# A change to a kernel

A Trainium2 kernel in raw Bass. Each change is traced through the code before it is run; then its result is given, and at the end why.

## The kernel

This version passes the check below.

~~~python
from contextlib import ExitStack
import concourse.bass as bass
import numpy as np
from concourse import mybir
F32 = mybir.dt.float32
BF16 = mybir.dt.bfloat16
I32 = mybir.dt.int32
ALU = mybir.AluOpType
ACT = mybir.ActivationFunctionType
P = 128
SQ = 32
FG = 4
HOT = 5
HG = 3
PARTS = 3
RING = 2
ROW_UNITS = 8
HIDDEN = 512
def hots(t):
    return 3 if t == 0 else HOT
def schedule(t):
    order = "c0 c1 c2 c3 c4 c5 c6 h0 c7 d" if t == 0 else "c0 h0 c1 f c2 1 c3 h1 c4 2 c5 3 c6 d"
    return [(x[0], int(x[1:] or 0)) for x in order.split()]
def units(t, kind, n_fields):
    h = hots(t)
    if kind == "h":
        return [range(a, min(a + HG, h)) for a in range(0, h, HG)]
    return [range(a, min(a + FG, n_fields)) for a in range(h, n_fields, FG)]
def slot_order(table_rows):
    by_size = sorted(range(len(table_rows)), key=lambda f: (table_rows[f], f))
    hot = sorted(by_size[:HOT])
    return hot + [f for f in range(len(table_rows)) if f not in hot]
def pick_order(fields, n_dense):
    n = len(fields)
    half = n // 2
    def row(slot_a, slot_b):
        a, b = sorted((fields[slot_a], fields[slot_b]))
        return a * (n - 1) - a * (a - 1) // 2 + b - a - 1
    order = []
    for j in range(n - 1):
        for k in range(1, half + 1):
            order.append(row(j, j + k) if j + k < n else row(j + k - n, j + 1))
    order += [n * (n - 1) // 2 + d for d in range(n_dense)]
    rows = np.array(order).reshape(-1, P).T
    columns = np.arange(HIDDEN).reshape(P, -1).T.reshape(-1)
    return rows[:, :, None], columns[None, None, :]
def lay_out_ids(ids, fields):
    of_tile = ids[:, fields].reshape(-1, P, len(fields))
    gathered = of_tile.transpose(1, 0, 2).reshape(-1, P)
    looked_up = of_tile[:, :, :HOT].transpose(0, 2, 1).reshape(-1, P)
    return np.ascontiguousarray(np.concatenate([gathered, looked_up]), dtype=np.int32)
def first_rows(_, table_rows, fields):
    begin = np.concatenate([[0], np.cumsum(table_rows)])
    return np.tile(begin[fields], (P, 1)).astype(np.int32)
def dlrm_tower(nc, dense, ids, starts, table, table_rows, fields, w1, b1, w2, b2, w3, out):
    N = starts.shape[1]
    B = dense.shape[0]
    TILES = B // P
    D = table.shape[1]
    ND = dense.shape[1]
    H1, H2 = w1.shape[2], w2.shape[1]
    DC = D // P
    Q = P // SQ
    HALF = N // 2
    F1 = N * HALF
    FC = F1 // P
    C1 = H1 // P
    C2 = H2 // P
    V = table_rows[fields[0]]
    VC = -(-V // P)
    VP = V // VC
    VH = VC // 2
    LOADS = 2 * HOT
    assert N == SQ and DC == 2 and ND == HALF and H1 == HIDDEN and VP * VC == V and VC % 2 == 0
    assert all(table_rows[f] == V for f in fields[:HOT])
    uses = [(t, kind, k) for t in range(TILES) for kind, k in schedule(t) if kind in "ch"]
    use_no = {use: n for n, use in enumerate(uses)}
    cold = [(t, k) for t in range(TILES) for k in range(len(units(t, "c", N)))]
    cold_no = {unit: n for n, unit in enumerate(cold)}
    assert all(sorted(k for kind, k in schedule(t) if kind == x) == list(range(len(units(t, x, N))))
               for t in range(TILES) for x in "ch")
    def uses_before(t):
        return sum(1 for use in uses if use[0] < t)
    def landed_count(n):
        return 16 * sum(len(units(t, "c", N)[k]) for t, k in cold[n % ROW_UNITS:n + 1:ROW_UNITS])
    with ExitStack() as ctx:
        def sb(name, shape, dt=F32):
            return ctx.enter_context(nc.sbuf_tensor(name, shape, dt))
        def psum(name, shape):
            return ctx.enter_context(nc.psum_tensor(name, shape, F32))
        def sem(name):
            return ctx.enter_context(nc.semaphore(name))
        ids_all = sb("ids_all", [P, TILES, N], I32)
        starts_sb = sb("starts_sb", [P, N], I32)
        rows_all = sb("rows_all", [P, TILES, N], I32)
        rows = [sb(f"rows{r}", [P, FG, D]) for r in range(ROW_UNITS)]
        turned = sb("turned", [P, DC, P, N])
        squares = sb("squares", [P, N * N])
        picked = sb("picked", [P, F1])
        dense_sb = sb("dense_sb", [P, TILES, ND])
        feats = sb("feats", [P, FC, P])
        hid1 = sb("hid1", [P, C1, P])
        hid2 = sb("hid2", [P, C2, P])
        y_row = [sb(f"y_row{u}", [1, P]) for u in range(2)]
        w1_sb = sb("w1_sb", [P, FC, H1])
        w2_sb = sb("w2_sb", [P, C1, H2])
        b1_sb = sb("b1_sb", [P, C1])
        ends = sb("ends", [2 * C2, P])
        ends_sb = sb("ends_sb", [P, 2 * C2])
        b2_sb = ends_sb[:, 0:C2]
        w3_sb = ends_sb[:, C2:2 * C2]
        ident = sb("ident", [P, P])
        loaded = [sb(f"loaded{u}", [VP, VH, D]) for u in range(2)]
        parts = sb("parts", [VP, PARTS, HOT, VC, D], BF16)
        hot_ids = [sb(f"hot_ids{u}", [VP, HOT, P], I32) for u in range(2)]
        one_hot = sb("one_hot", [VP, VC, HOT, P], BF16)
        row_int = sb("row_int", [VP, VC], I32)
        row_no = sb("row_no", [VP, VC])
        ring_ps = [psum(f"ring_ps{k}", [P, DC, FG, P]) for k in range(RING)]
        dots_ps = psum("dots_ps", [P, SQ, N])
        feat_ps = psum("feat_ps", [P, FC, P])
        hid1_ps = feat_ps
        hid2_ps = psum("hid2_ps", [P, FC, P])
        y_ps = hid2_ps[0:1, C2, :]
        last_feat_ps = [ring_ps[0][:, b, :, :] for b in range(2)]
        last_hid1_ps = [ring_ps[1][:, b, 0, :] for b in range(2)]
        last_hid1_ps += [dots_ps[:, b * HALF:b * HALF + FG, :].rearrange("p g f -> p (g f)") for b in range(2)]
        last_hid2_ps = [bank[:, 0, :] for bank in last_feat_ps]
        ids_landed = [sem("first_ids_landed"), sem("ids_landed")]
        rows_known = sem("rows_known")
        weights_landed = sem("weights_landed")
        ends_landed = sem("ends_landed")
        ends_turned = sem("ends_turned")
        ends_moved = sem("ends_moved")
        dense_landed = sem("dense_landed")
        ident_zero = sem("ident_zero")
        ident_ready = sem("ident_ready")
        row_ints_made = sem("row_ints_made")
        row_nos_made = sem("row_nos_made")
        table_landed = [sem(f"table_landed{u}") for u in range(2)]
        parts_made_act = sem("parts_made_act")
        parts_made_dve = sem("parts_made_dve")
        hot_ids_landed = [sem(f"hot_ids_landed{u}") for u in range(2)]
        one_hot_made = sem("one_hot_made")
        rows_landed = [sem(f"rows_landed{r}") for r in range(ROW_UNITS)]
        ring_ready = sem("ring_ready")
        ring_moved = [sem("ring_moved_dve"), sem("ring_moved_act")]
        dots_ready = sem("dots_ready")
        squared = sem("squared")
        pairs_picked = [sem("pairs_picked_act"), sem("pairs_picked_dve")]
        dense_put = sem("dense_put")
        feat_ready = sem("feat_ready")
        feat_moved = sem("feat_moved")
        last_feat_moved = sem("last_feat_moved")
        hid1_ready = sem("hid1_ready")
        hid1_moved = sem("hid1_moved")
        hid2_ready = sem("hid2_ready")
        hid2_moved = sem("hid2_moved")
        y_ready = sem("y_ready")
        y_moved = sem("y_moved")
        y_stored = [sem(f"y_stored{u}") for u in range(2)]
        hot_parts = [(t, k) for t in range(TILES) for k in range(len(units(t, "h", N)))]
        def made_by(t, k):
            return hot_parts.index((t, k)) + 1
        def table_of(j):
            first = sum(table_rows[:fields[j // 2]])
            rows_of = table[first:first + V, :].rearrange("(p c) d -> p c d", c=VC)
            return rows_of[:, j % 2 * VH:(j % 2 + 1) * VH, :]
        def part(k, j):
            return parts[:, k, j // 2, j % 2 * VH:(j % 2 + 1) * VH, :]
        def split_after(t, kind, k):
            if kind != "c":
                return []
            n = cold_no[t, k]
            return [n] if n < LOADS else []
        def pick(copy, half):
            j, end = ((0, HALF - 1), (HALF - 1, N - 1))[half]
            flat = squares[:]
            pairs = bass.AP(flat.tensor, flat.offset + (N + 1) * j + 1, [list(flat.ap[0]), [N + 1, end - j], [1, HALF]])
            return copy(picked[:, j * HALF:end * HALF].rearrange("p (j k) -> p j k", k=HALF), pairs)
        block = ctx.enter_context(nc.Block())
        n_rows = P * TILES * N // P
        ids_cold = ids[0:n_rows, :].rearrange("(p a) b -> p (a b)", p=P).rearrange("p (t f) -> p t f", f=N)
        ids_hot = ids[n_rows:, :].rearrange("(t h) s -> t (h s)", h=HOT)
        @block.sync
        def _(sp):
            def load_hot_ids(t):
                sp.dma_start(hot_ids[t % 2][:].rearrange("p h s -> p (h s)"),
                             ids_hot[t:t + 1, :].to_broadcast([VP, HOT * P])).then_inc(hot_ids_landed[t % 2], 16)
            def load_table(j):
                if j > 1:
                    sp.wait_ge(parts_made_dve, 2 * (j - 1))
                sp.dma_start(loaded[j % 2][:], table_of(j)).then_inc(table_landed[j % 2], 16)
            sp.dma_start(ids_all[:, 0:1, :], ids_cold[:, 0:1, :]).then_inc(ids_landed[0], 16)
            sp.dma_start(starts_sb[:], starts).then_inc(ids_landed[0], 16)
            sp.dma_start(ids_all[:, 1:, :], ids_cold[:, 1:, :]).then_inc(ids_landed[1], 16)
            for j in range(2):
                load_table(j)
            for t in range(2):
                load_hot_ids(t)
            for j in range(2, 6):
                load_table(j)
            with nc.allow_non_contiguous_dma(reason="a bias column for each partition, a few hundred elements"):
                sp.dma_start(ends[0:C2, :], b2.rearrange("(c p) -> c p", p=P)).then_inc(ends_landed, 16)
                sp.dma_start(ends[C2:2 * C2, :], w3.rearrange("(c p) a -> c (p a)", p=P)).then_inc(ends_landed, 16)
                sp.dma_start(b1_sb[:], b1.rearrange("(p c) -> p c", c=C1)).then_inc(weights_landed, 16)
            sp.dma_start(w1_sb[:], w1).then_inc(weights_landed, 16)
            sp.dma_start(w2_sb[:], w2.rearrange("(p c) n -> p c n", c=C1)).then_inc(weights_landed, 16)
            sp.dma_start(dense_sb[:], dense.rearrange("(t p) d -> p t d", p=P)).then_inc(dense_landed, 16)
            for j in range(6, LOADS):
                load_table(j)
            for t in range(TILES):
                if t + 2 < TILES:
                    sp.wait_ge(one_hot_made, made_by(t, len(units(t, "h", N)) - 1))
                    load_hot_ids(t + 2)
                if t:
                    sp.wait_ge(y_moved, t)
                    sp.dma_start(out[(t - 1) * P:t * P, :].rearrange("b a -> a b"), y_row[(t - 1) % 2][:]).then_inc(y_stored[(t - 1) % 2], 16)
            sp.wait_ge(y_moved, TILES)
            sp.dma_start(out[(TILES - 1) * P:, :].rearrange("b a -> a b"), y_row[(TILES - 1) % 2][:]).then_inc(y_stored[(TILES - 1) % 2], 16)
            for u in range(2):
                sp.wait_ge(y_stored[u], 16 * (TILES // 2))
        @block.gpsimd
        def _(pool):
            pool.memset(ident[:], 0.0).then_inc(ident_zero, 1)
            pool.wait_ge(ident_zero, 1)
            pool.affine_select(out=ident[:], in_=ident[:], compare_op=ALU.not_equal, fill=1.0, base=0,
                               pattern=[[-1, P]], channel_multiplier=1).then_inc(ident_ready, 1)
            pool.iota(row_int[:], [[1, VC]], base=0, channel_multiplier=VC).then_inc(row_ints_made, 1)
            for n, (t, k) in enumerate(cold):
                if k == 0 and t < 2:
                    pool.wait_ge(rows_known, t + 1)
                if n >= ROW_UNITS:
                    before = cold[n - ROW_UNITS]
                    pool.wait_ge(ring_ready, DC * (use_no[before[0], "c", before[1]] + 1))
                for a, f in enumerate(units(t, "c", N)[k]):
                    pool.indirect_dma_start(
                        rows[n % ROW_UNITS][:, a, :], None, table,
                        bass.IndirectOffsetOnAxis(ap=rows_all[:, t, f:f + 1], axis=0),
                    ).then_inc(rows_landed[n % ROW_UNITS], 16)
        @block.tensor
        def _(pe):
            def ring_free(use, c):
                if use >= RING:
                    pe.wait_ge(ring_moved[c], use + 1 - RING)
            def turn(t, k):
                use, n = use_no[t, "c", k], cold_no[t, k]
                pe.wait_ge(rows_landed[n % ROW_UNITS], landed_count(n))
                for c in range(DC):
                    ring_free(use, c)
                    for a in range(len(units(t, "c", N)[k])):
                        last = pe.transpose(ring_ps[use % RING][:, c, a, :], rows[n % ROW_UNITS][:, a, c * P:(c + 1) * P], ident[:])
                    last.then_inc(ring_ready, 1)
            def look_up(t, k):
                use = use_no[t, "h", k]
                pe.wait_ge(one_hot_made, made_by(t, k))
                if t < 2:
                    pe.wait_ge(parts_made_dve, 4 * (units(t, "h", N)[k][-1] + 1))
                for c in range(DC):
                    ring_free(use, c)
                    for a, h in enumerate(units(t, "h", N)[k]):
                        for v in range(VC):
                            for x in range(PARTS):
                                last = pe.matmul(ring_ps[use % RING][:, c, a, :], parts[:, x, h, v, c * P:(c + 1) * P],
                                                 one_hot[:, v, h, :], start=(v == 0 and x == 0),
                                                 stop=(v == VC - 1 and x == PARTS - 1))
                    last.then_inc(ring_ready, 1)
            def dots(t):
                for moved in ring_moved:
                    pe.wait_ge(moved, uses_before(t + 1))
                if t:
                    pe.wait_ge(squared, 2 * t)
                for g in range(SQ):
                    for c in range(DC):
                        for q in range(Q):
                            x = turned[:, c, g * Q + q, :]
                            last = pe.matmul(dots_ps[q * SQ:(q + 1) * SQ, g, :], x, x, start=(c == 0), stop=(c == DC - 1))
                last.then_inc(dots_ready, 1)
            def feature(n):
                for half in pairs_picked:
                    pe.wait_ge(half, n + 1)
                pe.wait_ge(dense_put, n + 1)
                if n:
                    pe.wait_ge(hid1_moved, n * C1)
                for c in range(FC):
                    last = pe.transpose(feat_ps[:, c, :], picked[:, c * P:(c + 1) * P], ident[:])
                last.then_inc(feat_ready, 1)
            def layer1(n):
                if n == 0:
                    pe.wait_ge(weights_landed, 48)
                pe.wait_ge(feat_moved, n + 1)
                for m in range(C1):
                    for c in range(FC):
                        last = pe.matmul(hid1_ps[:, m, :], w1_sb[:, c, m * P:(m + 1) * P], feats[:, c, :],
                                         start=(c == 0), stop=(c == FC - 1))
                last.then_inc(hid1_ready, 1)
            def layer2(n):
                pe.wait_ge(hid1_moved, n * C1 + C1)
                if n:
                    pe.wait_ge(y_moved, n)
                for m in range(C2):
                    for c in range(C1):
                        last = pe.matmul(hid2_ps[:, m, :], w2_sb[:, c, m * P:(m + 1) * P], hid1[:, c, :],
                                         start=(c == 0), stop=(c == C1 - 1))
                last.then_inc(hid2_ready, 1)
            def layer3(n):
                pe.wait_ge(hid2_moved, n * C2 + C2)
                for c in range(C2):
                    last = pe.matmul(y_ps, w3_sb[:, c:c + 1], hid2[:, c, :], start=(c == 0), stop=(c == C2 - 1))
                last.then_inc(y_ready, 1)
            def last_tower(n):
                half = FC // 2
                pe.wait_ge(pairs_picked[0], n + 1)
                for c in range(FC):
                    if c == 1:
                        pe.wait_ge(pairs_picked[1], n + 1)
                        pe.wait_ge(dense_put, n + 1)
                    last = pe.transpose(last_feat_ps[c // half][:, c % half, :], picked[:, c * P:(c + 1) * P], ident[:])
                    if c % half == half - 1:
                        last.then_inc(feat_ready, 1)
                for h in range(2):
                    pe.wait_ge((feat_moved, last_feat_moved)[h], (n + 1, 1)[h])
                    for m in range(C1):
                        for c in range(h * half, (h + 1) * half):
                            last = pe.matmul(last_hid1_ps[m], w1_sb[:, c, m * P:(m + 1) * P], feats[:, c, :],
                                             start=(c == 0), stop=(c == FC - 1))
                        if h:
                            last.then_inc(hid1_ready, 1)
                for c in range(C1):
                    pe.wait_ge(hid1_moved, n * C1 + c + 1)
                    for m in range(C2):
                        last = pe.matmul(last_hid2_ps[m], w2_sb[:, c, m * P:(m + 1) * P], hid1[:, c, :],
                                         start=(c == 0), stop=(c == C1 - 1))
                        if c == C1 - 1:
                            last.then_inc(hid2_ready, 1)
                pe.wait_ge(y_moved, n)
                layer3(n)
            pe.wait_ge(ident_ready, 1)
            for t in range(TILES):
                for kind, k in schedule(t):
                    if kind == "c":
                        turn(t, k)
                    elif kind == "h":
                        look_up(t, k)
                    elif kind == "f":
                        feature(t - 1)
                    elif kind == "1":
                        layer1(t - 1)
                    elif kind == "2":
                        layer2(t - 1)
                    elif kind == "3":
                        layer3(t - 1)
                    else:
                        dots(t)
                if t == 0:
                    pe.wait_ge(ends_landed, 32)
                    pe.transpose(hid2_ps[:, 0, 0:2 * C2], ends[:], ident[0:2 * C2, 0:2 * C2]).then_inc(ends_turned, 1)
            last_tower(TILES - 1)
        def move_turned(eng, copy, c, t, kind, k):
            use, slots = use_no[t, kind, k], units(t, kind, N)[k]
            eng.wait_ge(ring_ready, DC * use + (1 + c))
            copy(turned[:, c, :, slots[0]:slots[-1] + 1],
                 ring_ps[use % RING][:, c, 0:len(slots), :].rearrange("p f s -> p s f")).then_inc(ring_moved[c], 1)
        @block.vector
        def _(dve):
            def make_one_hot(t, k):
                h = units(t, "h", N)[k]
                dve.wait_ge(hot_ids_landed[t % 2], 16 * (t // 2 + 1))
                for v in range(VC):
                    last = dve.tensor_scalar(one_hot[:, v, h[0]:h[-1] + 1, :], hot_ids[t % 2][:, h[0]:h[-1] + 1, :],
                                             row_no[:, v:v + 1], None, ALU.is_equal)
                last.then_inc(one_hot_made, 1)
            def split(j):
                dve.wait_ge(parts_made_act, 2 * j + 1)
                dve.tensor_tensor(loaded[j % 2][:], loaded[j % 2][:], part(0, j), ALU.subtract).then_inc(parts_made_dve, 1)
                dve.wait_ge(parts_made_act, 2 * j + 2)
                dve.tensor_tensor(part(2, j), loaded[j % 2][:], part(1, j), ALU.subtract).then_inc(parts_made_dve, 1)
            def square(t):
                dve.wait_ge(dots_ready, t + 1)
                if t:
                    dve.wait_ge(pairs_picked[0], t)
                    dve.wait_ge(pairs_picked[1], t)
                for rows_j in (slice(0, HALF), slice(HALF, N)):
                    dve.transpose(squares[:, rows_j.start * N:rows_j.stop * N].rearrange("p (j i) -> p j i", i=N),
                                  dots_ps[:, :, rows_j].rearrange("p s j -> p j s")).then_inc(squared, 1)
                if t:
                    dve.wait_ge(feat_ready, t)
                else:
                    dve.wait_ge(dense_landed, 16)
                dve.tensor_copy(picked[:, F1 - ND:], dense_sb[:, t, :]).then_inc(dense_put, 1)
                dve.wait_ge(squared, 2 * t + 2)
                pick(dve.tensor_copy, 1).then_inc(pairs_picked[1], 1)
            def move_y(n):
                dve.wait_ge(y_ready, n + 1)
                if n > 1:
                    dve.wait_ge(y_stored[n % 2], 16 * (n // 2))
                dve.tensor_copy(y_row[n % 2][:].rearrange("a (g q) -> a q g", q=Q),
                                y_ps.rearrange("a (q g) -> a q g", q=Q)).then_inc(y_moved, 1)
            def starts_of(n):
                return starts_sb[:].rearrange("p (a f) -> p a f", a=1).to_broadcast([P, n, N])
            dve.wait_ge(ids_landed[0], 32)
            dve.tensor_tensor(rows_all[:, 0:1, :], ids_all[:, 0:1, :], starts_of(1), ALU.add).then_inc(rows_known, 1)
            dve.wait_ge(ids_landed[1], 16)
            dve.tensor_tensor(rows_all[:, 1:, :], ids_all[:, 1:, :], starts_of(TILES - 1), ALU.add).then_inc(rows_known, 1)
            dve.wait_ge(row_ints_made, 1)
            dve.tensor_copy(row_no[:], row_int[:]).then_inc(row_nos_made, 1)
            dve.wait_ge(row_nos_made, 1)
            make_one_hot(0, 0)
            for t in range(TILES):
                if t == 1:
                    make_one_hot(1, 1)
                for kind, k in schedule(t):
                    if kind in "ch":
                        move_turned(dve, dve.tensor_copy, 0, t, kind, k)
                        for j in split_after(t, kind, k):
                            split(j)
                    if kind == "h" and t + 1 < TILES and not (t == 0 and k):
                        dve.wait_ge(ring_ready, DC * use_no[t, "h", k] + DC)
                        make_one_hot(t + 1, k)
                    if kind == "3":
                        move_y(t - 1)
                    if kind == "d":
                        square(t)
            n = TILES - 1
            dve.wait_ge(feat_ready, TILES + 1)
            dve.tensor_copy(feats[:, FC // 2:, :], last_feat_ps[1][:, 0:FC // 2, :]).then_inc(last_feat_moved, 1)
            dve.wait_ge(hid2_ready, TILES + 1)
            dve.tensor_scalar(hid2[:, 1, :], last_hid2_ps[1], b2_sb[:, 1:2], 0.0, ALU.add, ALU.max).then_inc(hid2_moved, 1)
            move_y(n)
        @block.scalar
        def _(act):
            def split(j):
                act.wait_ge(table_landed[j % 2], 16 * (j // 2 + 1))
                act.copy(part(0, j), loaded[j % 2][:]).then_inc(parts_made_act, 1)
                act.wait_ge(parts_made_dve, 2 * j + 1)
                act.copy(part(1, j), loaded[j % 2][:]).then_inc(parts_made_act, 1)
            def pick_first(t):
                act.wait_ge(squared, 2 * t + 2)
                if t:
                    act.wait_ge(feat_ready, t)
                pick(act.copy, 0).then_inc(pairs_picked[0], 1)
            def move_feature(n):
                act.wait_ge(feat_ready, n + 1)
                act.copy(feats[:], feat_ps[:]).then_inc(feat_moved, 1)
            def relu1(n):
                act.wait_ge(hid1_ready, n + 1)
                for m in range(C1):
                    act.activation(hid1[:, m, :], hid1_ps[:, m, :], ACT.Relu, bias=b1_sb[:, m:m + 1]).then_inc(hid1_moved, 1)
            def relu2(n):
                act.wait_ge(hid2_ready, n + 1)
                for m in range(C2):
                    act.activation(hid2[:, m, :], hid2_ps[:, m, :], ACT.Relu, bias=b2_sb[:, m:m + 1]).then_inc(hid2_moved, 1)
            for t in range(TILES):
                for kind, k in schedule(t):
                    if kind in "ch":
                        move_turned(act, act.copy, 1, t, kind, k)
                        for j in split_after(t, kind, k):
                            split(j)
                    elif kind == "f":
                        move_feature(t - 1)
                    elif kind == "1":
                        if t == 1:
                            act.wait_ge(weights_landed, 48)
                        relu1(t - 1)
                    elif kind == "2":
                        relu2(t - 1)
                    elif kind == "d":
                        pick_first(t)
                if t == 0:
                    act.wait_ge(ends_turned, 1)
                    act.copy(ends_sb[:], hid2_ps[:, 0, 0:2 * C2]).then_inc(ends_moved, 1)
                    act.wait_ge(ends_moved, 1)
            n = TILES - 1
            act.wait_ge(feat_ready, TILES)
            act.copy(feats[:, 0:FC // 2, :], last_feat_ps[0][:, 0:FC // 2, :]).then_inc(feat_moved, 1)
            for m in range(C1):
                act.wait_ge(hid1_ready, TILES + m)
                act.activation(hid1[:, m, :], last_hid1_ps[m], ACT.Relu, bias=b1_sb[:, m:m + 1]).then_inc(hid1_moved, 1)
            act.wait_ge(hid2_ready, TILES)
            act.activation(hid2[:, 0, :], last_hid2_ps[0], ACT.Relu, bias=b2_sb[:, 0:1]).then_inc(hid2_moved, 1)
def kernel(**inputs):
    import numpy as _np
    import concourse.bacc as _bacc
    from concourse import mybir as _mybir
    from concourse.bass_utils import run_bass_kernel_spmd as _run
    nc = _bacc.Bacc("TRN2", target_bir_lowering=False, num_devices=1)
    n_tables = sum(name.startswith("tbl_") for name in inputs)
    laid = {name: _np.ascontiguousarray(a) for name, a in inputs.items()}
    tables = [laid.pop(f"tbl_{f}") for f in range(n_tables)]
    table_rows = [a.shape[0] for a in tables]
    fields = slot_order(table_rows)
    laid["table"] = _np.concatenate(tables, axis=0)
    laid["ids"] = _np.ascontiguousarray(lay_out_ids(laid["ids"], fields))
    laid["starts"] = _np.ascontiguousarray(first_rows(laid["ids"].shape[1], table_rows, fields))
    n_samples, n_dense = laid["dense_ctx"].shape
    laid["dense_ctx"] = _np.ascontiguousarray(
        laid["dense_ctx"].reshape(n_samples // P, SQ, P // SQ, n_dense).transpose(0, 2, 1, 3).reshape(n_samples, n_dense))
    laid["W_top1"] = _np.ascontiguousarray(laid["W_top1"][pick_order(fields, n_dense)])
    arrays = {f"in_{name}": a for name, a in laid.items()}
    arg = {
        name: nc.dram_tensor(f"in_{name}", a.shape, _mybir.dt.from_np(a.dtype), kind="ExternalInput").ap()
        for name, a in laid.items()
    }
    out = nc.dram_tensor("out_0", (n_samples, 1), _mybir.dt.float32, kind="ExternalOutput").ap()
    dlrm_tower(nc, arg["dense_ctx"], arg["ids"], arg["starts"], arg["table"], table_rows, fields,
               arg["W_top1"], arg["b_top1"], arg["W_top2"], arg["b_top2"], arg["W_top3"], out)
    r = _run(nc, [arrays], core_ids=[0])
    return r.results[0]["out_0"]
~~~

## The check

Each version is built for the chip and then run in the instruction-level simulator with its race detector on. The run must end, and the outputs must be finite and agree with the reference within bounds. A version can fail by a data race, a semaphore race, a deadlock, NaN or inf, wrong values, a read of memory that it has not written, or a refusal by the build. The simulator fills memory that was never written with NaN and refuses most reads of bytes that still belong to an earlier tile.

## Change 1, to the kernel above

~~~diff
--- before.py
+++ after.py
@@ -12,20 +12,38 @@
 FG = 4
 HOT = 5
 HG = 3
+LOADED = 3
 PARTS = 3
 RING = 2
-ROW_UNITS = 8
+UNITS = 8
 HIDDEN = 512
 def hots(t):
     return 3 if t == 0 else HOT
-def schedule(t):
-    order = "c0 c1 c2 c3 c4 c5 c6 h0 c7 d" if t == 0 else "c0 h0 c1 f c2 1 c3 h1 c4 2 c5 3 c6 d"
+def schedule(t, n_tiles):
+    if t == 0:
+        order = "c0 c1 c2 c3 c4 c5 l0 l1 l2 c6 c7"
+    elif t == 1:
+        order = "d0 l0 d1 d2 l1 d3 d4 l2 d5 d6 l3 d7 l4 c0 c1 f c2 c3 c4 c5 c6 c7 1"
+    elif t < n_tiles:
+        order = "d0 l0 d1 d2 l1 d3 d4 2 l2 d5 d6 l3 3 d7 l4 c0 c1 f c2 c3 c4 c5 c6 c7 1"
+    else:
+        order = "d0 d1 d2 2 d3 d4 d5 3 d6 d7"
     return [(x[0], int(x[1:] or 0)) for x in order.split()]
 def units(t, kind, n_fields):
     h = hots(t)
     if kind == "h":
         return [range(a, min(a + HG, h)) for a in range(0, h, HG)]
-    return [range(a, min(a + FG, n_fields)) for a in range(h, n_fields, FG)]
+    n = n_fields - h
+    sizes = [n // UNITS + (k < n % UNITS) for k in range(UNITS)]
+    return [range(h + sum(sizes[:k]), h + sum(sizes[:k + 1])) for k in range(UNITS)]
+def ring_uses(t, n_tiles, n_fields):
+    for kind, k in schedule(t, n_tiles):
+        if kind == "c":
+            yield "c", k
+        if kind == "l":
+            for u, slots in enumerate(units(t, "h", n_fields)):
+                if k == slots[-1]:
+                    yield "h", u
 def slot_order(table_rows):
     by_size = sorted(range(len(table_rows)), key=lambda f: (table_rows[f], f))
     hot = sorted(by_size[:HOT])
@@ -71,18 +89,19 @@
     VP = V // VC
     VH = VC // 2
     LOADS = 2 * HOT
+    DG = SQ // 8
     assert N == SQ and DC == 2 and ND == HALF and H1 == HIDDEN and VP * VC == V and VC % 2 == 0
     assert all(table_rows[f] == V for f in fields[:HOT])
-    uses = [(t, kind, k) for t in range(TILES) for kind, k in schedule(t) if kind in "ch"]
+    uses = [(t, kind, k) for t in range(TILES) for kind, k in ring_uses(t, TILES, N)]
     use_no = {use: n for n, use in enumerate(uses)}
     cold = [(t, k) for t in range(TILES) for k in range(len(units(t, "c", N)))]
     cold_no = {unit: n for n, unit in enumerate(cold)}
-    assert all(sorted(k for kind, k in schedule(t) if kind == x) == list(range(len(units(t, x, N))))
-               for t in range(TILES) for x in "ch")
+    assert all(max(map(len, units(t, "c", N))) <= FG for t in range(TILES))
+    USES = UNITS + -(-HOT // HG)
     def uses_before(t):
         return sum(1 for use in uses if use[0] < t)
     def landed_count(n):
-        return 16 * sum(len(units(t, "c", N)[k]) for t, k in cold[n % ROW_UNITS:n + 1:ROW_UNITS])
+        return 16 * sum(len(units(t, "c", N)[k]) for t, k in cold[n % UNITS:n + 1:UNITS])
     with ExitStack() as ctx:
         def sb(name, shape, dt=F32):
             return ctx.enter_context(nc.sbuf_tensor(name, shape, dt))
@@ -93,7 +112,7 @@
         ids_all = sb("ids_all", [P, TILES, N], I32)
         starts_sb = sb("starts_sb", [P, N], I32)
         rows_all = sb("rows_all", [P, TILES, N], I32)
-        rows = [sb(f"rows{r}", [P, FG, D]) for r in range(ROW_UNITS)]
+        rows = [sb(f"rows{r}", [P, FG, D]) for r in range(UNITS)]
         turned = sb("turned", [P, DC, P, N])
         squares = sb("squares", [P, N * N])
         picked = sb("picked", [P, F1])
@@ -110,7 +129,7 @@
         b2_sb = ends_sb[:, 0:C2]
         w3_sb = ends_sb[:, C2:2 * C2]
         ident = sb("ident", [P, P])
-        loaded = [sb(f"loaded{u}", [VP, VH, D]) for u in range(2)]
+        loaded = [sb(f"loaded{u}", [VP, VH, D]) for u in range(LOADED)]
         parts = sb("parts", [VP, PARTS, HOT, VC, D], BF16)
         hot_ids = [sb(f"hot_ids{u}", [VP, HOT, P], I32) for u in range(2)]
         one_hot = sb("one_hot", [VP, VC, HOT, P], BF16)
@@ -137,12 +156,12 @@
         ident_ready = sem("ident_ready")
         row_ints_made = sem("row_ints_made")
         row_nos_made = sem("row_nos_made")
-        table_landed = [sem(f"table_landed{u}") for u in range(2)]
+        table_landed = [sem(f"table_landed{u}") for u in range(LOADED)]
         parts_made_act = sem("parts_made_act")
         parts_made_dve = sem("parts_made_dve")
         hot_ids_landed = [sem(f"hot_ids_landed{u}") for u in range(2)]
         one_hot_made = sem("one_hot_made")
-        rows_landed = [sem(f"rows_landed{r}") for r in range(ROW_UNITS)]
+        rows_landed = [sem(f"rows_landed{r}") for r in range(UNITS)]
         ring_ready = sem("ring_ready")
         ring_moved = [sem("ring_moved_dve"), sem("ring_moved_act")]
         dots_ready = sem("dots_ready")
@@ -168,11 +187,9 @@
             return rows_of[:, j % 2 * VH:(j % 2 + 1) * VH, :]
         def part(k, j):
             return parts[:, k, j // 2, j % 2 * VH:(j % 2 + 1) * VH, :]
-        def split_after(t, kind, k):
-            if kind != "c":
-                return []
-            n = cold_no[t, k]
-            return [n] if n < LOADS else []
+        def split_after(t, k):
+            n = cold_no[t, k] + 1
+            return [n] if n < UNITS else range(n, LOADS) if n == UNITS else []
         def pick(copy, half):
             j, end = ((0, HALF - 1), (HALF - 1, N - 1))[half]
             flat = squares[:]
@@ -188,27 +205,28 @@
                 sp.dma_start(hot_ids[t % 2][:].rearrange("p h s -> p (h s)"),
                              ids_hot[t:t + 1, :].to_broadcast([VP, HOT * P])).then_inc(hot_ids_landed[t % 2], 16)
             def load_table(j):
-                if j > 1:
-                    sp.wait_ge(parts_made_dve, 2 * (j - 1))
-                sp.dma_start(loaded[j % 2][:], table_of(j)).then_inc(table_landed[j % 2], 16)
+                if j >= LOADED:
+                    sp.wait_ge(parts_made_dve, 2 * (j + 1 - LOADED))
+                sp.dma_start(loaded[j % LOADED][:], table_of(j)).then_inc(table_landed[j % LOADED], 16)
             sp.dma_start(ids_all[:, 0:1, :], ids_cold[:, 0:1, :]).then_inc(ids_landed[0], 16)
             sp.dma_start(starts_sb[:], starts).then_inc(ids_landed[0], 16)
+            load_table(0)
+            load_table(1)
+            load_hot_ids(0)
+            load_table(2)
             sp.dma_start(ids_all[:, 1:, :], ids_cold[:, 1:, :]).then_inc(ids_landed[1], 16)
-            for j in range(2):
+            for j in range(3, 6):
                 load_table(j)
-            for t in range(2):
-                load_hot_ids(t)
-            for j in range(2, 6):
+            load_hot_ids(1)
+            for j in range(6, LOADS):
                 load_table(j)
             with nc.allow_non_contiguous_dma(reason="a bias column for each partition, a few hundred elements"):
                 sp.dma_start(ends[0:C2, :], b2.rearrange("(c p) -> c p", p=P)).then_inc(ends_landed, 16)
                 sp.dma_start(ends[C2:2 * C2, :], w3.rearrange("(c p) a -> c (p a)", p=P)).then_inc(ends_landed, 16)
                 sp.dma_start(b1_sb[:], b1.rearrange("(p c) -> p c", c=C1)).then_inc(weights_landed, 16)
+            sp.dma_start(dense_sb[:], dense.rearrange("(t p) d -> p t d", p=P)).then_inc(dense_landed, 16)
             sp.dma_start(w1_sb[:], w1).then_inc(weights_landed, 16)
             sp.dma_start(w2_sb[:], w2.rearrange("(p c) n -> p c n", c=C1)).then_inc(weights_landed, 16)
-            sp.dma_start(dense_sb[:], dense.rearrange("(t p) d -> p t d", p=P)).then_inc(dense_landed, 16)
-            for j in range(6, LOADS):
-                load_table(j)
             for t in range(TILES):
                 if t + 2 < TILES:
                     sp.wait_ge(one_hot_made, made_by(t, len(units(t, "h", N)) - 1))
@@ -230,81 +248,88 @@
             for n, (t, k) in enumerate(cold):
                 if k == 0 and t < 2:
                     pool.wait_ge(rows_known, t + 1)
-                if n >= ROW_UNITS:
-                    before = cold[n - ROW_UNITS]
+                if n >= UNITS:
+                    before = cold[n - UNITS]
                     pool.wait_ge(ring_ready, DC * (use_no[before[0], "c", before[1]] + 1))
                 for a, f in enumerate(units(t, "c", N)[k]):
                     pool.indirect_dma_start(
-                        rows[n % ROW_UNITS][:, a, :], None, table,
+                        rows[n % UNITS][:, a, :], None, table,
                         bass.IndirectOffsetOnAxis(ap=rows_all[:, t, f:f + 1], axis=0),
-                    ).then_inc(rows_landed[n % ROW_UNITS], 16)
+                    ).then_inc(rows_landed[n % UNITS], 16)
         @block.tensor
         def _(pe):
-            def ring_free(use, c):
+            def at(count, step, t, i):
+                return count if i is None else i * step + (count - t * step)
+            def ring_free(use, c, t, i):
                 if use >= RING:
-                    pe.wait_ge(ring_moved[c], use + 1 - RING)
-            def turn(t, k):
-                use, n = use_no[t, "c", k], cold_no[t, k]
-                pe.wait_ge(rows_landed[n % ROW_UNITS], landed_count(n))
+                    pe.wait_ge(ring_moved[c], at(use + 1 - RING, USES, t, i))
+            def turn(k, t, i):
+                use, slots = use_no[t, "c", k], units(t, "c", N)[k]
+                pe.wait_ge(rows_landed[k], at(landed_count(cold_no[t, k]), 16 * len(slots), t, i))
                 for c in range(DC):
-                    ring_free(use, c)
-                    for a in range(len(units(t, "c", N)[k])):
-                        last = pe.transpose(ring_ps[use % RING][:, c, a, :], rows[n % ROW_UNITS][:, a, c * P:(c + 1) * P], ident[:])
+                    ring_free(use, c, t, i)
+                    for a in range(len(slots)):
+                        last = pe.transpose(ring_ps[use % RING][:, c, a, :], rows[k][:, a, c * P:(c + 1) * P], ident[:])
                     last.then_inc(ring_ready, 1)
-            def look_up(t, k):
-                use = use_no[t, "h", k]
-                pe.wait_ge(one_hot_made, made_by(t, k))
+            def look_up(h, t, i):
+                u = h // HG
+                use, slots = use_no[t, "h", u], units(t, "h", N)[u]
+                if h == slots[0]:
+                    pe.wait_ge(one_hot_made, at(made_by(t, u), len(units(t, "h", N)), t, i))
                 if t < 2:
-                    pe.wait_ge(parts_made_dve, 4 * (units(t, "h", N)[k][-1] + 1))
+                    pe.wait_ge(parts_made_dve, 4 * h + 4)
                 for c in range(DC):
-                    ring_free(use, c)
-                    for a, h in enumerate(units(t, "h", N)[k]):
-                        for v in range(VC):
-                            for x in range(PARTS):
-                                last = pe.matmul(ring_ps[use % RING][:, c, a, :], parts[:, x, h, v, c * P:(c + 1) * P],
-                                                 one_hot[:, v, h, :], start=(v == 0 and x == 0),
-                                                 stop=(v == VC - 1 and x == PARTS - 1))
-                    last.then_inc(ring_ready, 1)
-            def dots(t):
-                for moved in ring_moved:
-                    pe.wait_ge(moved, uses_before(t + 1))
-                if t:
-                    pe.wait_ge(squared, 2 * t)
-                for g in range(SQ):
+                    if h == slots[0]:
+                        ring_free(use, c, t, i)
+                    for v in range(VC):
+                        for x in range(PARTS):
+                            last = pe.matmul(ring_ps[use % RING][:, c, h - slots[0], :], parts[:, x, h, v, c * P:(c + 1) * P],
+                                             one_hot[:, v, h, :], start=(v == 0 and x == 0),
+                                             stop=(v == VC - 1 and x == PARTS - 1))
+                    if h == slots[-1]:
+                        last.then_inc(ring_ready, 1)
+            def dots(k, t, i):
+                if k == 0:
+                    for moved in ring_moved:
+                        pe.wait_ge(moved, at(uses_before(t), USES, t, i))
+                    if t > 1:
+                        pe.wait_ge(squared, at(2 * (t - 1), 2, t, i))
+                for g in range(k * DG, (k + 1) * DG):
                     for c in range(DC):
                         for q in range(Q):
                             x = turned[:, c, g * Q + q, :]
                             last = pe.matmul(dots_ps[q * SQ:(q + 1) * SQ, g, :], x, x, start=(c == 0), stop=(c == DC - 1))
-                last.then_inc(dots_ready, 1)
-            def feature(n):
+                if (k + 1) * DG == SQ:
+                    last.then_inc(dots_ready, 1)
+            def feature(t, i):
                 for half in pairs_picked:
-                    pe.wait_ge(half, n + 1)
-                pe.wait_ge(dense_put, n + 1)
-                if n:
-                    pe.wait_ge(hid1_moved, n * C1)
+                    pe.wait_ge(half, at(t, 1, t, i))
+                pe.wait_ge(dense_put, at(t, 1, t, i))
+                if t > 1:
+                    pe.wait_ge(hid1_moved, at((t - 1) * C1, C1, t, i))
                 for c in range(FC):
                     last = pe.transpose(feat_ps[:, c, :], picked[:, c * P:(c + 1) * P], ident[:])
                 last.then_inc(feat_ready, 1)
-            def layer1(n):
-                if n == 0:
+            def layer1(t, i):
+                if t == 1:
                     pe.wait_ge(weights_landed, 48)
-                pe.wait_ge(feat_moved, n + 1)
+                pe.wait_ge(feat_moved, at(t, 1, t, i))
                 for m in range(C1):
                     for c in range(FC):
                         last = pe.matmul(hid1_ps[:, m, :], w1_sb[:, c, m * P:(m + 1) * P], feats[:, c, :],
                                          start=(c == 0), stop=(c == FC - 1))
                 last.then_inc(hid1_ready, 1)
-            def layer2(n):
-                pe.wait_ge(hid1_moved, n * C1 + C1)
-                if n:
-                    pe.wait_ge(y_moved, n)
+            def layer2(t, i):
+                pe.wait_ge(hid1_moved, at((t - 1) * C1, C1, t, i))
+                if t > 2:
+                    pe.wait_ge(y_moved, at(t - 2, 1, t, i))
                 for m in range(C2):
                     for c in range(C1):
                         last = pe.matmul(hid2_ps[:, m, :], w2_sb[:, c, m * P:(m + 1) * P], hid1[:, c, :],
                                          start=(c == 0), stop=(c == C1 - 1))
                 last.then_inc(hid2_ready, 1)
-            def layer3(n):
-                pe.wait_ge(hid2_moved, n * C2 + C2)
+            def layer3(t, i):
+                pe.wait_ge(hid2_moved, at((t - 1) * C2, C2, t, i))
                 for c in range(C2):
                     last = pe.matmul(y_ps, w3_sb[:, c:c + 1], hid2[:, c, :], start=(c == 0), stop=(c == C2 - 1))
                 last.then_inc(y_ready, 1)
@@ -334,31 +359,37 @@
                         if c == C1 - 1:
                             last.then_inc(hid2_ready, 1)
                 pe.wait_ge(y_moved, n)
-                layer3(n)
+                layer3(n + 2, None)
             pe.wait_ge(ident_ready, 1)
-            for t in range(TILES):
-                for kind, k in schedule(t):
+            def period(t, i=None):
+                for kind, k in schedule(t, TILES):
                     if kind == "c":
-                        turn(t, k)
-                    elif kind == "h":
-                        look_up(t, k)
+                        turn(k, t, i)
+                    elif kind == "l":
+                        look_up(k, t, i)
+                    elif kind == "d":
+                        dots(k, t, i)
                     elif kind == "f":
-                        feature(t - 1)
+                        feature(t, i)
                     elif kind == "1":
-                        layer1(t - 1)
+                        layer1(t, i)
                     elif kind == "2":
-                        layer2(t - 1)
-                    elif kind == "3":
-                        layer3(t - 1)
+                        layer2(t, i)
                     else:
-                        dots(t)
-                if t == 0:
-                    pe.wait_ge(ends_landed, 32)
-                    pe.transpose(hid2_ps[:, 0, 0:2 * C2], ends[:], ident[0:2 * C2, 0:2 * C2]).then_inc(ends_turned, 1)
+                        layer3(t, i)
+            period(0)
+            pe.wait_ge(ends_landed, 32)
+            pe.transpose(hid2_ps[:, 0, 0:2 * C2], ends[:], ident[0:2 * C2, 0:2 * C2]).then_inc(ends_turned, 1)
+            period(1)
+            with pe.Fori(2, TILES) as i:
+                period(2, i)
+            period(TILES)
             last_tower(TILES - 1)
         def move_turned(eng, copy, c, t, kind, k):
             use, slots = use_no[t, kind, k], units(t, kind, N)[k]
             eng.wait_ge(ring_ready, DC * use + (1 + c))
+            if t and kind == "h" and k == 0:
+                eng.wait_ge(dots_ready, t)
             copy(turned[:, c, :, slots[0]:slots[-1] + 1],
                  ring_ps[use % RING][:, c, 0:len(slots), :].rearrange("p f s -> p s f")).then_inc(ring_moved[c], 1)
         @block.vector
@@ -372,9 +403,9 @@
                 last.then_inc(one_hot_made, 1)
             def split(j):
                 dve.wait_ge(parts_made_act, 2 * j + 1)
-                dve.tensor_tensor(loaded[j % 2][:], loaded[j % 2][:], part(0, j), ALU.subtract).then_inc(parts_made_dve, 1)
+                dve.tensor_tensor(loaded[j % LOADED][:], loaded[j % LOADED][:], part(0, j), ALU.subtract).then_inc(parts_made_dve, 1)
                 dve.wait_ge(parts_made_act, 2 * j + 2)
-                dve.tensor_tensor(part(2, j), loaded[j % 2][:], part(1, j), ALU.subtract).then_inc(parts_made_dve, 1)
+                dve.tensor_tensor(part(2, j), loaded[j % LOADED][:], part(1, j), ALU.subtract).then_inc(parts_made_dve, 1)
             def square(t):
                 dve.wait_ge(dots_ready, t + 1)
                 if t:
@@ -406,21 +437,27 @@
             dve.tensor_copy(row_no[:], row_int[:]).then_inc(row_nos_made, 1)
             dve.wait_ge(row_nos_made, 1)
             make_one_hot(0, 0)
+            make_one_hot(1, 1)
+            split(0)
             for t in range(TILES):
-                if t == 1:
-                    make_one_hot(1, 1)
-                for kind, k in schedule(t):
-                    if kind in "ch":
-                        move_turned(dve, dve.tensor_copy, 0, t, kind, k)
-                        for j in split_after(t, kind, k):
+                for kind, k in ring_uses(t, TILES, N):
+                    if kind == "h" and k == 0:
+                        if t > 1:
+                            move_y(t - 2)
+                        if t + 1 < TILES:
+                            dve.wait_ge(ring_ready, DC * use_no[t, "h", k] + DC)
+                            make_one_hot(t + 1, k)
+                    move_turned(dve, dve.tensor_copy, 0, t, kind, k)
+                    if kind == "h" and k == 0 and t:
+                        square(t - 1)
+                    if kind == "c":
+                        for j in split_after(t, k):
                             split(j)
-                    if kind == "h" and t + 1 < TILES and not (t == 0 and k):
-                        dve.wait_ge(ring_ready, DC * use_no[t, "h", k] + DC)
-                        make_one_hot(t + 1, k)
-                    if kind == "3":
-                        move_y(t - 1)
-                    if kind == "d":
-                        square(t)
+                    if kind == "c" and k == 1 and 0 < t < TILES - 1:
+                        dve.wait_ge(ring_ready, DC * use_no[t, "h", 1] + DC)
+                        make_one_hot(t + 1, 1)
+            move_y(TILES - 2)
+            square(TILES - 1)
             n = TILES - 1
             dve.wait_ge(feat_ready, TILES + 1)
             dve.tensor_copy(feats[:, FC // 2:, :], last_feat_ps[1][:, 0:FC // 2, :]).then_inc(last_feat_moved, 1)
@@ -430,10 +467,10 @@
         @block.scalar
         def _(act):
             def split(j):
-                act.wait_ge(table_landed[j % 2], 16 * (j // 2 + 1))
-                act.copy(part(0, j), loaded[j % 2][:]).then_inc(parts_made_act, 1)
+                act.wait_ge(table_landed[j % LOADED], 16 * (j // LOADED + 1))
+                act.copy(part(0, j), loaded[j % LOADED][:]).then_inc(parts_made_act, 1)
                 act.wait_ge(parts_made_dve, 2 * j + 1)
-                act.copy(part(1, j), loaded[j % 2][:]).then_inc(parts_made_act, 1)
+                act.copy(part(1, j), loaded[j % LOADED][:]).then_inc(parts_made_act, 1)
             def pick_first(t):
                 act.wait_ge(squared, 2 * t + 2)
                 if t:
@@ -450,26 +487,29 @@
                 act.wait_ge(hid2_ready, n + 1)
                 for m in range(C2):
                     act.activation(hid2[:, m, :], hid2_ps[:, m, :], ACT.Relu, bias=b2_sb[:, m:m + 1]).then_inc(hid2_moved, 1)
+            split(0)
             for t in range(TILES):
-                for kind, k in schedule(t):
-                    if kind in "ch":
-                        move_turned(act, act.copy, 1, t, kind, k)
-                        for j in split_after(t, kind, k):
+                if t > 1:
+                    relu2(t - 2)
+                for kind, k in ring_uses(t, TILES, N):
+                    move_turned(act, act.copy, 1, t, kind, k)
+                    if kind == "h" and k == 0 and t:
+                        pick_first(t - 1)
+                    if kind == "c":
+                        for j in split_after(t, k):
                             split(j)
-                    elif kind == "f":
+                    if kind == "c" and k == 1 and t:
                         move_feature(t - 1)
-                    elif kind == "1":
-                        if t == 1:
-                            act.wait_ge(weights_landed, 48)
-                        relu1(t - 1)
-                    elif kind == "2":
-                        relu2(t - 1)
-                    elif kind == "d":
-                        pick_first(t)
                 if t == 0:
                     act.wait_ge(ends_turned, 1)
                     act.copy(ends_sb[:], hid2_ps[:, 0, 0:2 * C2]).then_inc(ends_moved, 1)
                     act.wait_ge(ends_moved, 1)
+                else:
+                    if t == 1:
+                        act.wait_ge(weights_landed, 48)
+                    relu1(t - 1)
+            relu2(TILES - 2)
+            pick_first(TILES - 1)
             n = TILES - 1
             act.wait_ge(feat_ready, TILES)
             act.copy(feats[:, 0:FC // 2, :], last_feat_ps[0][:, 0:FC // 2, :]).then_inc(feat_moved, 1)
~~~

### Trace

1. The diff, in order.
 - Constants: `LOADED = 3`, and `UNITS = 8` replaces `ROW_UNITS`.
 - `schedule` takes `n_tiles`, splits `h` into `l0..l4` and `d` into `d0..d7`, and moves the dots of tile t-1 into period t.
 - `units` spreads the cold slots over 8 units. `ring_uses` is new.
 - `DG` and `USES` are new, and the asserts change.
 - `loaded` and `table_landed` grow to three. `split_after` shifts by one.
 - `sync`: the load order and the wait in `load_table` change. `load_hot_ids(0)` and `load_hot_ids(1)` move apart.
 - `gpsimd`: a rename only.
 - `tensor`: waits go through `at`, and periods 2..TILES-1 sit in `pe.Fori`.
 - `move_turned` gains a `dots_ready` wait.
 - `vector`: `make_one_hot(1, 1)` and `split(0)` come before the tile loop, and `square` and `move_y` move.
 - `scalar`: `split(0)` comes before the loop, and the relus, picks and moves shift.

2. Unit sizes. For t=0, n=29 gives 4,4,4,4,4,3,3,3. For t>=1, n=27 gives 4,4,4,3,3,3,3,3. The maximum is 4 = `FG`, so `rows` and `ring_ps` hold every unit and the new assert holds.

3. Ring numbering. Tile 0 has c0..c5, h0, c6, c7, which is 9 uses (0..8). Tile 1 has h0 at l2, h1 at l4 and c0..c7, which is uses 9..18. Tile 2 is 19..28. `USES` = 8 + 2 = 10, which is even, so one traced body of `Fori` keeps `use % RING`. The row buffer is `n % 8 = k`, so `rows[k]` is right too.

4. Loop waits. `at(count, step, 2, i)` gives count + (i-2)*step. For c0 the count at t=2 is 16*(4+4+4)=192 with step 64, and at i=3 it is 256 = 16*16, which matches `landed_count`. `made_by(2,0)` = 4 with step 2 gives 6 at i=3, as the list does. `squared` is 2 at i=2 and 4 at i=3, covering `square(0)` and `square(1)`. The formulas agree.

5. Is `one_hot_made` still in the order that `made_by` assumes? `make_one_hot(0, 0)` gives 1, then `make_one_hot(1, 1)` gives 2, then `make_one_hot(1, 0)` gives 3. `made_by(1,0)` is 2, so `look_up(0)` of period 1 could pass its own wait before slots 0..2 are rewritten. However, d0 of period 1 comes earlier on PE and waits `ring_moved[0] >= 9`. The ninth increment comes from DVE moves issued after `make_one_hot(1, 0)`, on a queue the Trainium skill's PSUM page calls strict FIFO. That earlier wait covers the read.

6. What does the early `make_one_hot(1, 1)` need? It runs `dve.wait_ge(hot_ids_landed[t % 2], 16 * (t // 2 + 1))`, which is `hot_ids_landed[1] >= 16`. Only `load_hot_ids` with an odd t increments that semaphore, and the first such call is `load_hot_ids(1)`.

7. Where does SP issue it? SP's new order is ids tile 0, starts, `load_table(0)`, `load_table(1)`, `load_hot_ids(0)`, `load_table(2)`, ids rest, `for j in range(3, 6): load_table(j)`, then `load_hot_ids(1)`.
 - For j=0,1,2 the condition `j >= LOADED` is false, so there is no wait.
 - For j=3 the line `sp.wait_ge(parts_made_dve, 2 * (j + 1 - LOADED))` waits for 2*(1) = 2.
 - For j=4 it waits for 4, and for j=5 for 6.

 All three waits stand in front of `load_hot_ids(1)`.

8. Who brings `parts_made_dve` to 2? Only the two `tensor_tensor` lines of DVE `split(j)` do. The DVE stream is the `ids_landed` waits, the `row_no` work, `make_one_hot(0, 0)`, `make_one_hot(1, 1)`, then `split(0)`. So `split(0)` follows the wait of step 6.

 Can the front of that stream be reached?
 - `ids_landed[0] >= 32` and `ids_landed[1] >= 16` come from DMAs ahead of `load_table(3)`.
 - `row_ints_made` comes from Pool with nothing needed.
 - `make_one_hot(0, 0)` needs `hot_ids_landed[0] >= 16`, also issued before j=3.

 DVE therefore arrives at `hot_ids_landed[1] >= 16` with `parts_made_dve` = 0.

9. The circle: SP stands at `parts_made_dve >= 2`, whose producer is DVE `split(0)`. DVE stands at `hot_ids_landed[1] >= 16`, whose producer is SP's `load_hot_ids(1)`. Could another queue break it? `hot_ids` is loaded only by SP, and `parts_made_dve` is raised only by DVE. ACT's early `split(0)` finishes `part(0, 0)` and then waits `parts_made_dve >= 1`, so it stops too. PE turns c0, then c1, and stops at c2 on `ring_moved[0] >= 1`. Nothing depends on timing.

 In the old order `load_hot_ids(1)` came right after two table loads with no wait, and `make_one_hot(1, 1)` ran only at t=1. Both moves together close the cycle.

10. Remaining places.
 - The overwrite of `turned` in period t is held by `eng.wait_ge(dots_ready, t)` at h0 on both copying engines, and the c moves follow it in order.
 - `move_y(t - 2)` before the h0 move waits on PE's layer 3. PE reaches that after l3, whose `ring_free` needs only c7 of the previous tile, so no circle forms there.
 - Tables: load j=3 reuses `loaded[0]` after both subtractions of split 0. ACT's `copy(part(1,0))` precedes the second one through `parts_made_act >= 2`.

11. Space and build. The third `loaded` adds VH*1024 bytes per partition. V is not printed, so no total can be formed. `pe.Fori` with a register-valued wait is not defined in the printed lines, and the verdict does not rest on it.

12. Weighing: the SP/DVE cycle is certain on every schedule and is met during start-up, before the first tile is turned in full. No race or wrong value was found that would precede it. The run is expected to stop with instructions waiting on each other.

Verdict before the run: it deadlocks (chance of passing: 2 in 100).

### Result

The version deadlocked.

~~~text
DeadlockException: Deadlock detected!
simulate(): machine quiescent with 45 timeline(s) still parked — deadlock:
  core 0 I-1597: parked on SemWait { wait: SyncWait { sync_type: semaphore, id: 129, ant_name: Some("ring_moved_dve"), wait_mode: sem_ge_imm, wait_value: Some(1), wait_reg: None }, receive_overhead_ns: 29 }
  core 0 I-267: parked on SemWait { wait: SyncWait { sync_type: semaphore, id: 128, ant_name: Some("ring_ready"), wait_mode: sem_ge_imm, wait_value: Some(6), wait_reg: None }, receive_overhead_ns: 8 }
  core 0 I-3418: parked on SemWait { wait: SyncWait { sync_type: semaphore, id: 118, ant_name: Some("hot_ids_landed1"), wait_mode: sem_ge_imm, wait_value: Some(16), wait_reg: None }, receive_overhead_ns: 7 }
[cut]
~~~

## Trying a fix

Step 9 found this circle. DVE parks at `hot_ids_landed1` 16, PE at `ring_moved_dve` 1, and the parked `ring_ready` 6 is Pool's wait before unit 10. The message is cut before SP's line. `load_hot_ids(1)` must precede `load_table(3)`, SP's first waiting load.

~~~diff
--- before.py
+++ after.py
@@ -216,7 +216,7 @@
             load_table(2)
             sp.dma_start(ids_all[:, 1:, :], ids_cold[:, 1:, :]).then_inc(ids_landed[1], 16)
+            load_hot_ids(1)
             for j in range(3, 6):
                 load_table(j)
-            load_hot_ids(1)
             for j in range(6, LOADS):
                 load_table(j)
~~~

SP now issues `load_hot_ids(1)` before any wait, so DVE passes `make_one_hot(1, 1)`, runs `split(0)` and frees `load_table(3)`. Counts and space stay the same. The later waits were recounted through `last_tower` and no second circle or race was found. The remaining risk is in what the deadlock hid: the register-valued waits in `pe.Fori`, and `look_up(0)` of period 1, whose read rests on the earlier `ring_moved` wait. Chance of passing: 87 in 100.

The patched version passed the check.

The pass confirms the cause: with only this order changed, the check passes, and the patched version was not run on a chip. The patch cures the fault and adds no wait. Loads 3 to 5 are now issued behind one more load, and nothing else of the change is given up. DVE is the other place: `make_one_hot(1, 1)` would have to stand after `split(2)`, because `load_table(5)` needs `parts_made_dve` at 6.

## Why change 1 failed

The deciding rule comes from the code: each wait's only possible first producer sits behind the other wait in an in-order stream. Before the change `load_hot_ids(1)` preceded every guarded table load, and `make_one_hot(1, 1)` came after tile 0. A chip would hang too, since the unsatisfiable wait is in the program (not run on a chip).

The trace in hindsight. Steps 6 to 9 decided it, and they hold: recounting gives the same values. ACT's stop at `parts_made_dve >= 1` is not in the printed part of the message. The patched version keeps the third `loaded` buffer and the `pe.Fori` waits, so both doubts of step 11 are settled for the build and the simulator. It also keeps the orders checked in steps 5 and 10, which met no complaint there.

To carry over. When a load is moved behind guarded loads in its issuing engine's stream, or its consumer moves earlier on another engine, check that no guard in front of the load has its producer behind that consumer's wait. Run both streams by hand until each reaches a wait that the other has not yet met.
